# Attention loop regrouped into two-chunk rounds, with paired-head score matmuls, one stacked query tile per quad, and early x and weight loads

A Trainium2 kernel in Tile, reviewed for correctness before it was run.

## The reference

~~~python
import numpy as np
import jax
import jax.numpy as jnp
def _softmax(x, axis=-1):
    return jax.nn.softmax(x, axis=axis)
def _gelu(x):
    return jax.nn.gelu(x, approximate=True)
def _silu(x):
    return jax.nn.silu(x)
def _sigmoid(x):
    return jax.nn.sigmoid(x)
def _layernorm(x, axis=-1, eps=1e-05):
    m = jnp.mean(x, axis=axis, keepdims=True)
    v = jnp.var(x, axis=axis, keepdims=True)
    return (x - m) / jnp.sqrt(v + eps)
def _scatter_add(tgt, idx, src, axis=0):
    return tgt.at[idx].add(src)
def _segment_sum(src, seg, n):
    return jax.ops.segment_sum(src, seg, n)
kernel_name = 'mk_seq_preln_d1_jaxref_r4_3aadac'
def setup_inputs(seed: int=0):
    np.random.seed(seed)
    _w = jnp.asarray
    def _L0_attn_setup():
        import jax, jax.numpy as jnp
        import numpy as np
        B, S, D = (4, 256, 512)
        H, G = (16, 2)
        HD = D // H
        def rotate_half(x):
            x1, x2 = (x[..., :x.shape[-1] // 2], x[..., x.shape[-1] // 2:])
            return jnp.concatenate([-x2, x1], axis=-1)
        key = jax.random.key(seed)
        ks = jax.random.split(key, 9)
        scale = 0.02
        return {'x': jax.random.normal(ks[0], (B, S, D), jnp.float32), 'wq': jax.random.normal(ks[1], (D, D), jnp.float32) * scale, 'bq': jnp.zeros((D,), jnp.float32), 'wk': jax.random.normal(ks[2], (D, G * HD), jnp.float32) * scale, 'bk': jnp.zeros((G * HD,), jnp.float32), 'wv': jax.random.normal(ks[3], (D, G * HD), jnp.float32) * scale, 'bv': jnp.zeros((G * HD,), jnp.float32), 'wo': jax.random.normal(ks[4], (D, D), jnp.float32) * scale, 'bo': jnp.zeros((D,), jnp.float32)}
    _L0_attn_in = _L0_attn_setup()
    def _L0_ffn_setup():
        import jax, jax.numpy as jnp
        import numpy as np
        E4M3_MAX = 448.0
        def _quant_e4m3(t):
            amax = jnp.max(jnp.abs(t)).astype(jnp.float32)
            scale = jnp.maximum(amax / E4M3_MAX, 1e-12)
            fp8 = (t.astype(jnp.float32) / scale).astype(jnp.float8_e4m3fn)
            return (fp8, scale)
        def _scaled_mm(a_fp8, b_fp8, sa, sb):
            acc = jnp.matmul(a_fp8.astype(jnp.float32), b_fp8.astype(jnp.float32))
            return (acc * (sa * sb)).astype(jnp.bfloat16)
        key = jax.random.key(seed)
        k1, k2 = jax.random.split(key)
        x = jax.random.normal(k1, (4, 512, 512), dtype=jnp.bfloat16)
        weight = (jax.random.normal(k2, (512, 512), dtype=jnp.bfloat16) * 0.02).astype(jnp.bfloat16)
        return {'x': x, 'weight': weight}
    _L0_ffn_in = _L0_ffn_setup()
    _d = {'L0_attn_x': _L0_attn_in['x'], 'L0_attn_wq': _L0_attn_in['wq'], 'L0_attn_bq': _L0_attn_in['bq'], 'L0_attn_wk': _L0_attn_in['wk'], 'L0_attn_bk': _L0_attn_in['bk'], 'L0_attn_wv': _L0_attn_in['wv'], 'L0_attn_bv': _L0_attn_in['bv'], 'L0_attn_wo': _L0_attn_in['wo'], 'L0_attn_bo': _L0_attn_in['bo'], 'L0_ffn_weight': _L0_ffn_in['weight']}
    _x0 = _d['L0_attn_x']
    _d['L0_attn_x'] = jax.random.normal(jax.random.fold_in(jax.random.key(seed), 1), (2, 2048, 512), dtype=_x0.dtype)
    del _x0
    return _d
def reference(L0_attn_x, L0_attn_wq, L0_attn_bq, L0_attn_wk, L0_attn_bk, L0_attn_wv, L0_attn_bv, L0_attn_wo, L0_attn_bo, L0_ffn_weight):
    def _L0_attn_ref(x, wq, bq, wk, bk, wv, bv, wo, bo):
        import jax, jax.numpy as jnp
        import numpy as np
        B, S, D = (4, 256, 512)
        H, G = (16, 2)
        HD = D // H
        def rotate_half(x):
            x1, x2 = (x[..., :x.shape[-1] // 2], x[..., x.shape[-1] // 2:])
            return jnp.concatenate([-x2, x1], axis=-1)
        b, s, d = x.shape
        hd = HD
        q = (x @ wq + bq).reshape(b, s, H, hd)
        k = (x @ wk + bk).reshape(b, s, G, hd)
        v = (x @ wv + bv).reshape(b, s, G, hd)
        inv_freq = 1.0 / 2500 ** (jnp.arange(0, hd, 2, dtype=jnp.float32) / hd)
        t = jnp.arange(s, dtype=jnp.float32)
        freqs = jnp.outer(t, inv_freq)
        freqs = jnp.concatenate([freqs, freqs], -1)
        sin = jnp.sin(freqs)[:, None, :]
        cos = jnp.cos(freqs)[:, None, :]
        q = q * cos + rotate_half(q) * sin
        q = q * hd ** (-0.5)
        k = k * cos + rotate_half(k) * sin
        reps = H // G
        k_exp = jnp.repeat(k, reps, axis=2)
        v_exp = jnp.repeat(v, reps, axis=2)
        scores = jnp.einsum('bqhd,bkhd->bhqk', q, k_exp) * hd ** (-0.5)
        attn = jax.nn.softmax(scores, axis=-1)
        out = jnp.einsum('bhqk,bkhd->bqhd', attn, v_exp).reshape(b, s, d)
        return out @ wo + bo
    def _L0_ffn_ref(x, weight):
        import jax, jax.numpy as jnp
        import numpy as np
        E4M3_MAX = 448.0
        def _quant_e4m3(t):
            amax = jnp.max(jnp.abs(t)).astype(jnp.float32)
            scale = jnp.maximum(amax / E4M3_MAX, 1e-12)
            fp8 = (t.astype(jnp.float32) / scale).astype(jnp.float8_e4m3fn)
            return (fp8, scale)
        def _scaled_mm(a_fp8, b_fp8, sa, sb):
            acc = jnp.matmul(a_fp8.astype(jnp.float32), b_fp8.astype(jnp.float32))
            return (acc * (sa * sb)).astype(jnp.bfloat16)
        w_fp8, w_scale = _quant_e4m3(weight)
        x2d = x.reshape(-1, x.shape[-1])
        x_fp8, x_scale = _quant_e4m3(x2d)
        out2d = _scaled_mm(x_fp8, w_fp8.T, x_scale, w_scale)
        return out2d.reshape(*x.shape[:-1], out2d.shape[-1])
    x = L0_attn_x
    x = x + _L0_attn_ref(_layernorm(x, axis=-1), L0_attn_wq, L0_attn_bq, L0_attn_wk, L0_attn_bk, L0_attn_wv, L0_attn_bv, L0_attn_wo, L0_attn_bo)
    x = x + _L0_ffn_ref(_layernorm(x, axis=-1), L0_ffn_weight)
    return x
_drawn_inputs = setup_inputs
def setup_inputs(seed=0):
    import zlib
    import numpy as np
    out = dict(_drawn_inputs(seed))
    spreads = {'L0_attn_bq': (0.0, 0.8),
     'L0_attn_bk': (0.0, 0.8),
     'L0_attn_bv': (0.0, 0.1),
     'L0_attn_bo': (0.0, 0.1)}
    factors = {'L0_attn_wq': 8.0, 'L0_attn_wk': 8.0, 'L0_attn_wv': 8.0}
    for name, (base, spread) in spreads.items():
        noise = np.random.default_rng([zlib.crc32(name.encode()), seed]).standard_normal(out[name].shape)
        drawn = base * np.exp(spread * noise) if base else spread * noise
        out[name] = jnp.asarray(drawn.astype(out[name].dtype))
    for name, factor in factors.items():
        out[name] = (out[name] * factor).astype(out[name].dtype)
    return out
~~~

## The kernel before

This version passed the check below.

~~~python
from contextlib import ExitStack
import concourse.bass as bass
import concourse.tile as tile
from concourse import bass_isa, mybir
from concourse._compat import with_exitstack
from concourse.masks import make_identity
F32 = mybir.dt.float32
F32R = mybir.dt.float32r
BF16 = mybir.dt.bfloat16
U32 = mybir.dt.uint32
AF = mybir.ActivationFunctionType
ALU = mybir.AluOpType
AX = mybir.AxisListType
P = 128
HEADS = 16
GROUPS = 2
HD = 32
TB = 512
NT = TB // P
EPS = 1e-5
E4M3_MAX = 448.0
@with_exitstack
def preln_attn_fp8_ffn_kernel(
    ctx: ExitStack,
    tc: tile.TileContext,
    x: bass.AP,
    wq: bass.AP,
    bq: bass.AP,
    wk: bass.AP,
    bk: bass.AP,
    wv: bass.AP,
    bv: bass.AP,
    wo: bass.AP,
    bo: bass.AP,
    w_ffn: bass.AP,
    cos_t: bass.AP,
    sin_t: bass.AP,
    rot_t: bass.AP,
    out: bass.AP,
):
    nc = tc.nc
    B, S, D = x.shape
    NB = S // TB
    NTS = S // P
    NKB = S // TB
    DC = D // P
    NBLK = B * NB
    QUADS = HEADS // 4
    KD = GROUPS * HD
    SCALE = 1.0 / HD
    HB = 256
    HT = HB // P
    HALVES = TB // HB
    ROUND = 4
    ROUNDS = NTS // ROUND
    LEAD = 3
    const = ctx.enter_context(tc.tile_pool(name="const", bufs=1))
    xpool = ctx.enter_context(tc.tile_pool(name="x", bufs=2))
    keys = ctx.enter_context(tc.tile_pool(name="keys", bufs=1))
    wide = ctx.enter_context(tc.tile_pool(name="wide", bufs=1))
    ppool = ctx.enter_context(tc.tile_pool(name="p", bufs=8))
    papool = ctx.enter_context(tc.tile_pool(name="pa", bufs=3))
    w2 = ctx.enter_context(tc.tile_pool(name="w2", bufs=6))
    cs = ctx.enter_context(tc.tile_pool(name="cs", bufs=1))
    small = ctx.enter_context(tc.tile_pool(name="small", bufs=4))
    dram = ctx.enter_context(tc.tile_pool(name="dram", bufs=1, space=bass.MemoryType.DRAM))
    ps_t = ctx.enter_context(tc.tile_pool(name="ps_t", bufs=1, space=bass.MemoryType.PSUM))
    ps_s = ctx.enter_context(tc.tile_pool(name="ps_s", bufs=2, space=bass.MemoryType.PSUM))
    ps_av = ctx.enter_context(tc.tile_pool(name="ps_av", bufs=1, space=bass.MemoryType.PSUM))
    ps_work = ctx.enter_context(tc.tile_pool(name="ps_work", bufs=1, space=bass.MemoryType.PSUM))
    def t2(name, dtype=F32):
        return w2.tile([P, TB], dtype, tag="w2", name=name)
    spread = [0]
    def bank(name, dtype=F32):
        shape = [P, TB * 4 // mybir.dt.size(dtype)] if dtype != F32 else [P, TB]
        if attending[0]:
            return ps_work.tile(shape, dtype, tag="work", name=name)
        spread[0] += 1
        kind = spread[0] % 4
        if kind < 2:
            return ps_t.tile([P, TB], F32, tag="EO"[kind], name=name)
        if kind == 2:
            return ps_work.tile([P, TB], F32, tag="work", name=name)
        return ps_av.tile([P, TB], F32, tag="av", name=name)
    attending = [False]
    x_in = x.rearrange("b (n t p) d -> (b n) p t d", t=NT, p=P)
    y_out = out.rearrange("b (n t p) d -> (b n) p t d", t=NT, p=P)
    def load_x(n, name):
        t = xpool.tile([P, NT, D], F32, tag="x", name=f"x_{name}_{n}")
        nc.sync.dma_start(t, x_in[n])
        return t
    x0 = load_x(0, "kv")
    wk_sb = const.tile([P, DC, KD], F32, tag="wk", name="wk_sb")
    nc.scalar.dma_start(wk_sb, wk.rearrange("(c p) n -> p c n", p=P))
    wv_sb = const.tile([P, DC, KD], F32, tag="wv", name="wv_sb")
    nc.scalar.dma_start(wv_sb, wv.rearrange("(c p) n -> p c n", p=P))
    rot_sb = const.tile([P, P], F32, tag="rot", name="rot_sb")
    nc.scalar.dma_start(rot_sb, rot_t)
    wq_sb = const.tile([P, DC, D], F32, tag="wq", name="wq_sb")
    nc.scalar.dma_start(wq_sb, wq.rearrange("(c p) n -> p c n", p=P))
    bq_sb = const.tile([P, DC], F32, tag="bq", name="bq_sb")
    bk_sb = const.tile([KD, 1], F32, tag="bk", name="bk_sb")
    with nc.allow_non_contiguous_dma(reason="biases onto partitions"):
        nc.scalar.dma_start(bq_sb, bq.rearrange("(c p) -> p c", p=P))
        nc.scalar.dma_start(bk_sb, bk.rearrange("(p o) -> p o", o=1))
    bv_sb = const.tile([P, KD], F32, tag="bv", name="bv_sb")
    nc.scalar.dma_start(bv_sb, bv.partition_broadcast(P))
    wo_sb = const.tile([P, DC, D], F32, tag="wo", name="wo_sb")
    nc.scalar.dma_start(wo_sb, wo.rearrange("(c p) n -> p c n", p=P))
    bo_sb = const.tile([P, D], F32, tag="bo", name="bo_sb")
    nc.scalar.dma_start(bo_sb, bo.partition_broadcast(P))
    ident = const.tile([P, P], F32, tag="ident", name="ident")
    make_identity(nc, ident)
    ident_bf = const.tile([P, P], BF16, tag="ident_bf", name="ident_bf")
    nc.vector.tensor_copy(ident_bf, ident)
    neg_half = const.tile([P, NT], F32, tag="neg_half", name="neg_half")
    nc.gpsimd.memset(neg_half, -0.5)
    ones = const.tile([P, HD], F32, tag="ones", name="ones")
    nc.gpsimd.memset(ones, 1.0)
    sel = const.tile([P, 4, P], F32R, tag="sel", name="sel")
    nc.gpsimd.memset(sel.bitcast(F32), 0.0)
    for j in range(4):
        nc.gpsimd.memset(sel[j * HD : j * HD + 2, j, :].bitcast(F32), -1.0)
    mrow = const.tile([P, HB], F32R, tag="mrow", name="mrow")
    nc.gpsimd.memset(mrow.bitcast(F32), 0.0)
    def layernorm_stats(src, mean, rstd, name):
        stats = small.tile([P, NT, 6], F32, tag="stats", name=f"stats_{name}")
        mv = small.tile([P, NT, 2], F32, tag="mv", name=f"mv_{name}")
        for i in range(NT):
            nc.vector.bn_stats(stats[:, i, :], src[:, i, :])
            nc.vector.bn_aggr(mv[:, i, :], stats[:, i, :])
            if i % 2:
                yield
        var = small.tile([P, NT], F32, tag="var", name=f"var_{name}")
        nc.vector.tensor_scalar(var, mv[:, :, 1], EPS, None, ALU.add)
        nc.vector.tensor_copy(mean, mv[:, :, 0])
        nc.gpsimd.tensor_tensor(rstd, var, neg_half, ALU.pow)
    def quantized_scale(amax, scale, inv):
        whole = small.tile([P, 1], F32, tag="whole", name="whole")
        nc.gpsimd.partition_all_reduce(whole, amax, P, bass_isa.ReduceOp.max)
        nc.vector.tensor_scalar(scale, whole, 1.0 / E4M3_MAX, 1e-12, ALU.mult, ALU.max)
        nc.vector.reciprocal(inv, scale)
    def round_e4m3(dst, v, magic):
        nc.vector.tensor_scalar(
            magic.bitcast(U32), v.bitcast(U32), 0x7F800000, None, ALU.bitwise_and
        )
        nc.vector.tensor_scalar(magic, magic, 2.0**-6, 1.5 * 2.0**20, ALU.max, ALU.mult)
        nc.gpsimd.tensor_tensor(v, v, magic, ALU.add)
        nc.vector.tensor_tensor(dst, v, magic, ALU.subtract)
    def halves(src, rows, name):
        hi = t2(f"hi_{name}", F32R)
        lo = t2(f"lo_{name}", F32R)
        nc.scalar.copy(hi[:rows], src)
        nc.gpsimd.tensor_tensor(lo[:rows], src, hi[:rows].bitcast(F32), ALU.subtract)
        return hi, lo
    mean1 = const.tile([P, NBLK, NT], F32, tag="mean1", name="mean1")
    rstd1 = const.tile([P, NBLK, NT], F32, tag="rstd1", name="rstd1")
    def load_tables(n):
        blk = n % NB
        csb = cs.tile([P, 2, TB], F32, tag="cs", name=f"cs_{n}")
        nc.sync.dma_start(csb[:, 0, :], cos_t[:, blk * TB : (blk + 1) * TB])
        nc.sync.dma_start(csb[:, 1, :], sin_t[:, blk * TB : (blk + 1) * TB])
        return csb
    def normalized(n, xt, xnT, name):
        def normalize(i):
            xn = t2(f"xn_{name}_{i}")
            nc.vector.tensor_scalar(
                xn,
                xt[:, i, :],
                mean1[:, n, i : i + 1],
                rstd1[:, n, i : i + 1],
                ALU.subtract,
                ALU.mult,
            )
            return xn
        xn = normalize(0)
        yield
        for i in range(NT):
            ahead = normalize(i + 1) if i + 1 < NT else None
            tp = bank(f"tp_{name}_{i}")
            for c in range(DC):
                nc.tensor.transpose(tp[:, c * P : (c + 1) * P], xn[:, c * P : (c + 1) * P], ident)
            nc.scalar.copy(
                xnT[:, :, i * P : (i + 1) * P], tp.rearrange("p (c t) -> p c t", c=DC)
            )
            xn = ahead
            yield
    def product(dst, lhs, rhs):
        for c in range(DC):
            nc.tensor.matmul(dst, lhs(c), rhs(c), start=(c == 0), stop=(c == DC - 1))
            if c < DC - 1:
                yield
    def rope(dst, src, bias, rows, csb, name):
        q = t2(f"q_{name}")
        nc.scalar.activation(q[:rows], src[:rows], AF.Identity, bias=bias)
        yield
        r = bank(f"r_{name}")
        nc.tensor.matmul(r[:rows], rot_sb[:rows, :rows], q[:rows], start=True, stop=True)
        u = t2(f"u_{name}")
        nc.vector.tensor_tensor(u[:rows], r[:rows], csb[:rows, 1, :], ALU.mult)
        nc.gpsimd.tensor_tensor(q[:rows], q[:rows], csb[:rows, 0, :], ALU.mult)
        nc.gpsimd.tensor_tensor(dst, u[:rows], q[:rows], ALU.add)
        yield
    kS, dkS, kS_far, dkS_far, vX = {}, {}, {}, {}, {}
    kx = const.tile([KD, HB + TB], F32, tag="kx", name="kx")
    def key_tile(what, b, g):
        return keys.tile([P, S], F32R, tag=f"{what}{g}", name=f"{what}_{b}_{g}")
    for g in range(GROUPS):
        kS[0, g] = key_tile("kS", 0, g)
        dkS[0, g] = key_tile("dkS", 0, g)
        for b in range(1, B):
            for what, far in (("kS", kS_far), ("dkS", dkS_far)):
                far[b, g] = dram.tile(
                    [P, S], F32, tag=f"{what}_far_{b}_{g}", name=f"{what}_far_{b}_{g}"
                )
    def fetch_keys(what, b, g):
        near, far = (kS, kS_far) if what == "kS" else (dkS, dkS_far)
        near[b, g] = key_tile(what, b, g)
        nc.sync.dma_start(near[b, g].bitcast(F32), far[b, g])
    def project_kv(n, xt=None):
        b, blk = divmod(n, NB)
        if xt is None:
            xt = load_x(n, "kv")
            yield
            yield
        csb = load_tables(n)
        yield from layernorm_stats(xt, mean1[:, n, :], rstd1[:, n, :], f"1_{n}")
        yield
        xnT = wide.tile([P, DC, TB], F32, tag="xnT", name=f"xnT_kv_{n}")
        yield from normalized(n, xt, xnT, f"kv_{n}")
        if b not in vX:
            vX[b] = wide.tile([P, NTS, GROUPS, HD], F32, tag="vX", name=f"vX_{b}", bufs=2)
        pk = bank(f"pk_{n}")
        yield from product(pk[:KD], lambda c: wk_sb[:, c, :], lambda c: xnT[:, c, :])
        if blk == 0:
            nc.gpsimd.memset(kx[:, :HB], 0.0)
        else:
            nc.gpsimd.tensor_copy(kx[:, :HB], kx[:, TB:])
        yield from rope(kx[:, HB:], pk, bk_sb, KD, csb, f"k_{n}")
        for i in range(NT):
            pv = bank(f"pv_{n}_{i}")
            for c in range(DC):
                nc.tensor.matmul(
                    pv[:, :KD],
                    xnT[:, c, i * P : (i + 1) * P],
                    wv_sb[:, c, :],
                    start=(c == 0),
                    stop=(c == DC - 1),
                )
            nc.vector.tensor_tensor(
                vX[b][:, blk * NT + i, :, :],
                pv[:, :KD].rearrange("p (g d) -> p g d", g=GROUPS),
                bv_sb.rearrange("p (g d) -> p g d", g=GROUPS),
                ALU.add,
            )
            yield
        cols = slice(blk * TB, (blk + 1) * TB)
        for what, near, far in (("k", kS, kS_far), ("dk", dkS, dkS_far)):
            if what == "k":
                src = kx[:, HB:]
            else:
                src = t2(f"dk_{n}")[:KD]
                nc.gpsimd.tensor_tensor(src, kx[:, HB:], kx[:, :TB], ALU.subtract)
            hi, lo = halves(src, KD, f"{what}_{n}")
            for g in range(GROUPS):
                for r in range(4):
                    part = (lo if r >= 2 else hi)[g * HD : (g + 1) * HD, :].bitcast(F32)
                    rows = slice(r * HD, (r + 1) * HD)
                    if b == 0:
                        nc.sync.dma_start(near[b, g][rows, cols].bitcast(F32), part)
                    else:
                        nc.sync.dma_start(far[b, g][rows, cols], part)
            yield
    q_raw = {}
    def project_q(n):
        xt = load_x(n, "q")
        csb = load_tables(n)
        yield
        yield
        xnT = wide.tile([P, DC, TB], F32, tag="xnT", name=f"xnT_q_{n}")
        yield from normalized(n, xt, xnT, f"q_{n}")
        q = wide.tile([P, QUADS, TB], F32, tag="q", name=f"q_{n}", bufs=2)
        for m in range(QUADS):
            pq = bank(f"pq_{n}_{m}")
            yield from product(
                pq, lambda c, m=m: wq_sb[:, c, m * P : (m + 1) * P], lambda c: xnT[:, c, :]
            )
            yield from rope(q[:, m, :], pq, bq_sb[:, m : m + 1], P, csb, f"q_{n}_{m}")
        q_raw[n] = q
    quads = [(n, quad) for n in range(NBLK) for quad in range(QUADS)]
    units = [(k, half) for k in range(len(quads)) for half in range(HALVES)]
    qst = {}
    def stack_queries(k):
        n, quad = quads[k]
        hi, lo = halves(q_raw[n][:, quad, :], P, f"q_{n}_{quad}")
        qst[k] = []
        for j in range(4):
            t = wide.tile([P, TB], F32R, tag=f"qst{j}", name=f"qst_{k}_{j}", bufs=2)
            for r in range(4):
                part = (lo if r % 2 else hi)[j * HD : (j + 1) * HD, :].bitcast(F32)
                nc.sync.dma_start(t[r * HD : (r + 1) * HD, :].bitcast(F32), part)
            qst[k].append(t)
    def batch(k):
        return quads[k][0] // NB
    def group(k):
        return quads[k][1] // (QUADS // GROUPS)
    def scores_for_maxima():
        for u, (k, half) in enumerate(units):
            part = small.tile([P, HT, 4, NKB], F32, tag="part", name=f"part_{u}", bufs=3)
            for i in range(HT):
                for kb in range(NKB):
                    for j in range(4):
                        s = ps_s.tile([P, TB], F32, tag="s", name=f"s_{u}_{i}_{kb}_{j}")
                        at = (half * HT + i) * P
                        nc.tensor.matmul(
                            s,
                            qst[k][j][:, at : at + P],
                            kS[batch(k), group(k)][:, kb * TB : (kb + 1) * TB],
                            start=True,
                            stop=True,
                        )
                        nc.vector.tensor_reduce(part[:, i, j, kb : kb + 1], s, AX.X, ALU.max)
                        if j == 1:
                            yield u
                    if (i, kb) == (HT - 1, NKB - 1):
                        mview = mrow.rearrange("p (i j r) -> p i j r", i=HT, j=4)
                        mx = small.tile([P, HT, 4], F32, tag="mx", name=f"mx_{u}")
                        nc.vector.tensor_reduce(mx, part, AX.X, ALU.max)
                        nc.vector.tensor_copy(mview[:, :, :, 0], mx)
                        nc.vector.tensor_tensor(
                            mview[:, :, :, 1], mx, mview[:, :, :, 0].bitcast(F32), ALU.subtract
                        )
                    yield u
    maxima = {}
    def gather_maxima(u):
        tp = ps_s.tile([P, TB], F32, tag="s", name=f"mtp_{u}")
        for i in range(HT):
            nc.tensor.transpose(
                tp[:, i * P : (i + 1) * P], mrow[:, i * P : (i + 1) * P].bitcast(F32), ident
            )
        mT = wide.tile([P, HB], F32R, tag="mT", name=f"mT_{u}")
        nc.scalar.copy(mT, tp[:, :HB])
        maxima[u] = mT
    mean2 = const.tile([P, NBLK, NT], F32, tag="mean2", name="mean2")
    rstd2 = const.tile([P, NBLK, NT], F32, tag="rstd2", name="rstd2")
    amax2 = const.tile([P, NBLK * NT], F32, tag="amax2", name="amax2")
    y_far = [
        dram.tile([P, NT, D], F32, tag=f"y_far_{n}", name=f"y_far_{n}") for n in range(NBLK)
    ]
    def finish_block(n, attn):
        xt = load_x(n, "res")
        for _ in range(2):
            yield
        for i in range(NT):
            nc.gpsimd.tensor_tensor(xt[:, i, :], xt[:, i, :], bo_sb, ALU.add)
            po = bank(f"po_{n}_{i}")
            yield from product(
                po, lambda c, i=i: attn[:, c, i * P : (i + 1) * P], lambda c: wo_sb[:, c, :]
            )
            nc.vector.tensor_tensor(xt[:, i, :], po, xt[:, i, :], ALU.add)
            yield
        nc.sync.dma_start(y_far[n], xt)
        yield from layernorm_stats(xt, mean2[:, n, :], rstd2[:, n, :], f"2_{n}")
        yield
        for i in range(NT):
            t = t2(f"xn2_{n}_{i}")
            nc.vector.tensor_scalar(
                t,
                xt[:, i, :],
                mean2[:, n, i : i + 1],
                rstd2[:, n, i : i + 1],
                ALU.subtract,
                ALU.mult,
            )
            nc.vector.tensor_reduce(
                amax2[:, n * NT + i : n * NT + i + 1], t, AX.X, ALU.max, apply_absolute_value=True
            )
            yield
    w_scale = const.tile([P, 1], F32, tag="w_scale", name="w_scale")
    wT = const.tile([P, DC, D], BF16, tag="wT", name="wT")
    def prepare_weight():
        w_all = xpool.tile([P, DC, D], BF16, tag="x", name="w_ffn")
        w = [w_all[:, o, :] for o in range(DC)]
        wmax = small.tile([P, DC], F32, tag="wmax", name="wmax")
        nc.sync.dma_start(w_all, w_ffn.rearrange("(c p) k -> p c k", p=P))
        yield
        yield
        for o in range(DC):
            nc.vector.tensor_reduce(
                wmax[:, o : o + 1], w[o], AX.X, ALU.max, apply_absolute_value=True
            )
            yield
        wmax1 = small.tile([P, 1], F32, tag="wmax1", name="wmax1")
        nc.vector.tensor_reduce(wmax1, wmax, AX.X, ALU.max)
        inv = const.tile([P, 1], F32, tag="winv", name="winv")
        quantized_scale(wmax1, w_scale, inv)
        yield
        for o in range(DC):
            v = t2(f"w_scaled_{o}")
            nc.vector.tensor_scalar(v, w[o], inv, None, ALU.mult)
            magic = t2(f"w_magic_{o}")
            round_e4m3(w[o], v, magic)
            yield
            yield
            tp = ps_work.tile([P, DC, P], BF16, tag="work", name=f"wtp_{o}")
            for c in range(DC):
                nc.tensor.transpose(tp[:, c, :], w[o][:, c * P : (c + 1) * P], ident_bf)
            nc.scalar.copy(wT[:, :, o * P : (o + 1) * P], tp)
            yield
    def run(steps):
        for _ in steps:
            pass
    run(project_kv(0, x0))
    run(project_q(0))
    stack_queries(0)
    for n in range(1, NB):
        run(project_kv(n))
    stack_queries(1)
    scores = scores_for_maxima()
    for _ in range(HT * NKB * 2):
        next(scores)
    gather_maxima(0)
    attending[0] = True
    queue = []
    attn_of = {}
    def work():
        while queue:
            try:
                next(queue[0])
                return
            except StopIteration:
                queue.pop(0)
    def enqueue(u):
        k, half = units[u]
        n, quad = quads[k]
        if half == 0 and quad == 0:
            if n + 1 < NBLK:
                queue.append(project_q(n + 1))
            if NB + n < NBLK:
                queue.append(project_kv(NB + n))
            if n == NB:
                queue.append(prepare_weight())
        if half == 0:
            if k + 1 < len(quads) and k + 1 not in qst:
                while quads[k + 1][0] not in q_raw:
                    work()
                stack_queries(k + 1)
            b = batch(k)
            if b + 1 < B and n == (b + 1) * NB - 1:
                if quad == 2:
                    fetch_keys("kS", b + 1, 0)
                    fetch_keys("dkS", b + 1, 0)
            if b > 0 and n == b * NB and quad == 0:
                fetch_keys("kS", b, 1)
                fetch_keys("dkS", b, 1)
    finishing = []
    def finish_heads(u, avs):
        k, half = units[u]
        n, quad = quads[k]
        both = w2.tile([P, 2, HB], F32, tag="w2", name=f"both_{u}")
        nc.scalar.copy(both, avs)
        yield
        for c in range(HB // P):
            piece = both[:, 1, c * P : (c + 1) * P]
            nc.vector.reciprocal(piece, piece)
            yield
        nc.gpsimd.tensor_tensor(
            attn_of[n][:, quad, half * HB : (half + 1) * HB], both[:, 0, :], both[:, 1, :], ALU.mult
        )
        if quad == QUADS - 1 and half == HALVES - 1:
            queue.append(finish_block(n, attn_of.pop(n)))
    def step_finishing():
        for f in list(finishing):
            if next(f, "end") == "end":
                finishing.remove(f)
    def columns(u, chunks, probs, pairs, avs):
        k, half = units[u]
        for kc, p in zip(chunks, probs):
            for j in range(4):
                nc.tensor.matmul(
                    avs[j * HD : (j + 1) * HD, 0, :],
                    vX[batch(k)][:, kc, group(k), :],
                    p[:, j, :],
                    start=(kc == 0),
                    stop=(kc == NTS - 1),
                    tile_position=(0, j * HD),
                    skip_group_check=True,
                )
        for i, pa in enumerate(pairs):
            for j in range(4):
                nc.tensor.matmul(
                    avs[j * HD : (j + 1) * HD, 1, :],
                    ones,
                    pa[:, j, :],
                    start=False,
                    stop=(chunks[-1] == NTS - 1 and i == len(pairs) - 1),
                    tile_position=(0, j * HD),
                    skip_group_check=True,
                )
    def add_pair(u, kc, a, b):
        pa = papool.tile([P, 4, HB], F32, tag="pa", name=f"pa_{u}_{kc}")
        nc.gpsimd.tensor_tensor(pa, a, b, ALU.add)
        return pa
    def close_round(before):
        u, r, chunks, probs, pairs = before
        if r == 0:
            avs_of[u] = ps_av.tile([P, 2, HB], F32, tag="av", name=f"avs_{u}")
        columns(u, chunks, probs, pairs, avs_of[u])
        if r == ROUNDS - 1:
            f = finish_heads(u, avs_of.pop(u))
            next(f)
            finishing.append(f)
    avs_of = {}
    before = None
    with tc.manual_schedule():
        for _ in range(LEAD):
            next(scores)
        for u, (k, half) in enumerate(units):
            n, quad = quads[k]
            if half == 0 and quad == 0:
                attn_of[n] = wide.tile(
                    [P, QUADS, TB], F32, tag="attn", name=f"attn_{n}", bufs=2
                )
            enqueue(u)
            banks = [
                ps_t.tile([P, 4, HB], F32, tag="EO"[parity], name=f"T_{u}_{parity}")
                for parity in range(2)
            ]
            for r in range(ROUNDS):
                chunks = list(range(r * ROUND, (r + 1) * ROUND))
                probs, pairs = [], []
                for slot, kc in enumerate(chunks):
                    T = banks[kc % 2]
                    if kc < 2:
                        for j in range(4):
                            nc.tensor.matmul(
                                T[:, j, :],
                                sel[:, j, :],
                                maxima[u],
                                start=(j % 2 == 0),
                                stop=True,
                                skip_group_check=True,
                            )
                    for j in range(4):
                        nc.tensor.matmul(
                            T[:, j, :],
                            dkS[batch(k), group(k)][:, kc * P : (kc + 1) * P],
                            qst[k][j][:, half * HB : (half + 1) * HB],
                            start=False,
                            stop=True,
                            skip_group_check=True,
                        )
                    p = ppool.tile([P, 4, HB], F32, tag="p", name=f"p_{u}_{kc}")
                    nc.scalar.activation(p, T, AF.Exp, scale=SCALE)
                    probs.append(p)
                    next(scores, None)
                    step_finishing()
                    if slot == 1:
                        pairs.append(add_pair(u, kc, *probs[:2]))
                    if slot in (1, 2) or (slot == 3 and n < NB):
                        work()
                    if r == ROUNDS - 1 and slot == 3 and u + 1 < len(units):
                        gather_maxima(u + 1)
                if before is not None:
                    close_round(before)
                pairs.append(add_pair(u, kc, *probs[2:]))
                before = (u, r, chunks, probs, pairs)
        close_round(before)
        while finishing:
            step_finishing()
        while queue:
            work()
    xmax = small.tile([P, 1], F32, tag="xmax", name="xmax")
    nc.vector.tensor_reduce(xmax, amax2, AX.X, ALU.max)
    x_scale = small.tile([P, 1], F32, tag="x_scale", name="x_scale")
    x_inv = small.tile([P, 1], F32, tag="x_inv", name="x_inv")
    quantized_scale(xmax, x_scale, x_inv)
    y_scale = small.tile([P, 1], F32, tag="y_scale", name="y_scale")
    nc.vector.tensor_tensor(y_scale, x_scale, w_scale, ALU.mult)
    for n in range(NBLK):
        yt = wide.tile([P, NT, D], F32, tag="attn", name=f"y_{n}", bufs=2)
        nc.sync.dma_start(yt, y_far[n])
        for half in range(NT // 2):
            v = ppool.tile([P, 2, D], F32, tag="p", name=f"v8_{n}_{half}")
            magic = ppool.tile([P, 2, D], F32, tag="p", name=f"magic_{n}_{half}")
            xq = ppool.tile([P, 2, D], BF16, tag="p", name=f"xq_{n}_{half}")
            for h in range(2):
                i = 2 * half + h
                nc.vector.tensor_scalar(
                    v[:, h, :],
                    yt[:, i, :],
                    mean2[:, n, i : i + 1],
                    rstd2[:, n, i : i + 1],
                    ALU.subtract,
                    ALU.mult,
                )
            nc.vector.tensor_scalar(v, v, x_inv, None, ALU.mult)
            round_e4m3(xq, v, magic)
            for h in range(2):
                i = 2 * half + h
                tp = ps_s.tile([P, DC, P], BF16, tag="s", name=f"xtp_{n}_{i}")
                for c in range(DC):
                    nc.tensor.transpose(tp[:, c, :], xq[:, h, c * P : (c + 1) * P], ident_bf)
                xqT = w2.tile([P, DC, P], BF16, tag="w2", name=f"xqT_{n}_{i}")
                nc.scalar.copy(xqT, tp)
                py = ps_t.tile([P, D], F32, tag="EO"[i % 2], name=f"py_{n}_{i}")
                for c in range(DC):
                    nc.tensor.matmul(
                        py, xqT[:, c, :], wT[:, c, :], start=(c == 0), stop=(c == DC - 1)
                    )
                y = w2.tile([P, D], BF16, tag="w2", name=f"y_{n}_{i}")
                nc.scalar.activation(y, py, AF.Copy, scale=y_scale)
                nc.gpsimd.tensor_tensor(yt[:, i, :], yt[:, i, :], y, ALU.add)
        nc.sync.dma_start(y_out[n], yt)
_INS = [
    "L0_attn_x",
    "L0_attn_wq",
    "L0_attn_bq",
    "L0_attn_wk",
    "L0_attn_bk",
    "L0_attn_wv",
    "L0_attn_bv",
    "L0_attn_wo",
    "L0_attn_bo",
    "L0_ffn_weight",
]
_OUTS = [((2, 2048, 512), "float32")]
def _tables(seq):
    import numpy as np
    exponent = np.arange(0, HD, 2, dtype=np.float32) / np.float32(HD)
    inv_freq = np.float32(1.0) / np.power(np.float64(2500), exponent).astype(np.float32)
    freqs = np.outer(inv_freq, np.arange(seq, dtype=np.float32)).astype(np.float32)
    freqs = np.tile(freqs, (P // (HD // 2), 1))
    rot = np.zeros((P, P), np.float32)
    for m in range(P):
        lower = m % HD < HD // 2
        rot[m + HD // 2 if lower else m - HD // 2, m] = -1.0 if lower else 1.0
    return {"cos": np.cos(freqs), "sin": np.sin(freqs), "rot": rot}
def kernel(**inputs):
    import numpy as _np
    import concourse.bacc as _bacc
    import concourse.tile as _tile
    from concourse import mybir as _mybir
    from concourse.bass_utils import run_bass_kernel_spmd as _run
    nc = _bacc.Bacc("TRN2", target_bir_lowering=False, num_devices=1)
    arrays, args = {}, []
    given = {name: inputs[name] for name in _INS}
    given.update(_tables(inputs["L0_attn_x"].shape[1]))
    for name, a in given.items():
        a = _np.ascontiguousarray(a)
        arrays[f"in_{name}_dram"] = a
        args.append(nc.dram_tensor(f"in_{name}_dram", a.shape, _mybir.dt.from_np(a.dtype), kind="ExternalInput").ap())
    for i, (shape, dtype) in enumerate(_OUTS):
        dt = _mybir.dt.from_np(_np.dtype(dtype))
        args.append(nc.dram_tensor(f"out_{i}_dram", shape, dt, kind="ExternalOutput").ap())
    with _tile.TileContext(nc) as tc:
        preln_attn_fp8_ffn_kernel(tc, *args)
    r = _run(nc, [arrays], core_ids=[0])
    return r.results[0]["out_0_dram"]
~~~

## The change

The change halves the attention round to two key chunks and folds each pair of heads into one 512-column accumulating matmul, which needs the four stacked query tiles merged into one `[P, 4, TB]` tile. Loads of x and of the FFN weight move out of the background generators into `enqueue`, so that data is in SBUF before a generator needs it. A third x buffer pays for this and two probability buffers are given up. Background work is re-paced to the shorter rounds, and the small maxima updates move from VectorE to ScalarE and GpSimd.

~~~diff
--- before.py
+++ after.py
@@ -50,16 +50,16 @@
     SCALE = 1.0 / HD
     HB = 256
     HT = HB // P
     HALVES = TB // HB
-    ROUND = 4
+    ROUND = 2
     ROUNDS = NTS // ROUND
-    LEAD = 3
+    LEAD = 4
     const = ctx.enter_context(tc.tile_pool(name="const", bufs=1))
-    xpool = ctx.enter_context(tc.tile_pool(name="x", bufs=2))
+    xpool = ctx.enter_context(tc.tile_pool(name="x", bufs=3))
     keys = ctx.enter_context(tc.tile_pool(name="keys", bufs=1))
     wide = ctx.enter_context(tc.tile_pool(name="wide", bufs=1))
-    ppool = ctx.enter_context(tc.tile_pool(name="p", bufs=8))
+    ppool = ctx.enter_context(tc.tile_pool(name="p", bufs=6))
     papool = ctx.enter_context(tc.tile_pool(name="pa", bufs=3))
     w2 = ctx.enter_context(tc.tile_pool(name="w2", bufs=6))
     cs = ctx.enter_context(tc.tile_pool(name="cs", bufs=1))
     small = ctx.enter_context(tc.tile_pool(name="small", bufs=4))
@@ -216,14 +216,10 @@
     def fetch_keys(what, b, g):
         near, far = (kS, kS_far) if what == "kS" else (dkS, dkS_far)
         near[b, g] = key_tile(what, b, g)
         nc.sync.dma_start(near[b, g].bitcast(F32), far[b, g])
-    def project_kv(n, xt=None):
+    def project_kv(n, xt):
         b, blk = divmod(n, NB)
-        if xt is None:
-            xt = load_x(n, "kv")
-            yield
-            yield
         csb = load_tables(n)
         yield from layernorm_stats(xt, mean1[:, n, :], rstd1[:, n, :], f"1_{n}")
         yield
         xnT = wide.tile([P, DC, TB], F32, tag="xnT", name=f"xnT_kv_{n}")
@@ -271,12 +267,10 @@
                     else:
                         nc.sync.dma_start(far[b, g][rows, cols], part)
             yield
     q_raw = {}
-    def project_q(n):
-        xt = load_x(n, "q")
+    def project_q(n, xt):
         csb = load_tables(n)
-        yield
         yield
         xnT = wide.tile([P, DC, TB], F32, tag="xnT", name=f"xnT_q_{n}")
         yield from normalized(n, xt, xnT, f"q_{n}")
         q = wide.tile([P, QUADS, TB], F32, tag="q", name=f"q_{n}", bufs=2)
@@ -292,15 +286,13 @@
     qst = {}
     def stack_queries(k):
         n, quad = quads[k]
         hi, lo = halves(q_raw[n][:, quad, :], P, f"q_{n}_{quad}")
-        qst[k] = []
+        qst[k] = wide.tile([P, 4, TB], F32R, tag="qst", name=f"qst_{k}", bufs=2)
         for j in range(4):
-            t = wide.tile([P, TB], F32R, tag=f"qst{j}", name=f"qst_{k}_{j}", bufs=2)
             for r in range(4):
                 part = (lo if r % 2 else hi)[j * HD : (j + 1) * HD, :].bitcast(F32)
-                nc.sync.dma_start(t[r * HD : (r + 1) * HD, :].bitcast(F32), part)
-            qst[k].append(t)
+                nc.sync.dma_start(qst[k][r * HD : (r + 1) * HD, j, :].bitcast(F32), part)
     def batch(k):
         return quads[k][0] // NB
     def group(k):
         return quads[k][1] // (QUADS // GROUPS)
@@ -313,9 +305,9 @@
                         s = ps_s.tile([P, TB], F32, tag="s", name=f"s_{u}_{i}_{kb}_{j}")
                         at = (half * HT + i) * P
                         nc.tensor.matmul(
                             s,
-                            qst[k][j][:, at : at + P],
+                            qst[k][:, j, at : at + P],
                             kS[batch(k), group(k)][:, kb * TB : (kb + 1) * TB],
                             start=True,
                             stop=True,
                         )
@@ -325,10 +317,10 @@
                     if (i, kb) == (HT - 1, NKB - 1):
                         mview = mrow.rearrange("p (i j r) -> p i j r", i=HT, j=4)
                         mx = small.tile([P, HT, 4], F32, tag="mx", name=f"mx_{u}")
                         nc.vector.tensor_reduce(mx, part, AX.X, ALU.max)
-                        nc.vector.tensor_copy(mview[:, :, :, 0], mx)
-                        nc.vector.tensor_tensor(
+                        nc.scalar.copy(mview[:, :, :, 0], mx)
+                        nc.gpsimd.tensor_tensor(
                             mview[:, :, :, 1], mx, mview[:, :, :, 0].bitcast(F32), ALU.subtract
                         )
                     yield u
     maxima = {}
@@ -346,12 +338,9 @@
     amax2 = const.tile([P, NBLK * NT], F32, tag="amax2", name="amax2")
     y_far = [
         dram.tile([P, NT, D], F32, tag=f"y_far_{n}", name=f"y_far_{n}") for n in range(NBLK)
     ]
-    def finish_block(n, attn):
-        xt = load_x(n, "res")
-        for _ in range(2):
-            yield
+    def finish_block(n, xt, attn):
         for i in range(NT):
             nc.gpsimd.tensor_tensor(xt[:, i, :], xt[:, i, :], bo_sb, ALU.add)
             po = bank(f"po_{n}_{i}")
             yield from product(
@@ -377,15 +366,11 @@
             )
             yield
     w_scale = const.tile([P, 1], F32, tag="w_scale", name="w_scale")
     wT = const.tile([P, DC, D], BF16, tag="wT", name="wT")
-    def prepare_weight():
-        w_all = xpool.tile([P, DC, D], BF16, tag="x", name="w_ffn")
+    def prepare_weight(w_all):
         w = [w_all[:, o, :] for o in range(DC)]
         wmax = small.tile([P, DC], F32, tag="wmax", name="wmax")
-        nc.sync.dma_start(w_all, w_ffn.rearrange("(c p) k -> p c k", p=P))
-        yield
-        yield
         for o in range(DC):
             nc.vector.tensor_reduce(
                 wmax[:, o : o + 1], w[o], AX.X, ALU.max, apply_absolute_value=True
             )
@@ -410,12 +395,12 @@
     def run(steps):
         for _ in steps:
             pass
     run(project_kv(0, x0))
-    run(project_q(0))
+    run(project_q(0, x0))
     stack_queries(0)
     for n in range(1, NB):
-        run(project_kv(n))
+        run(project_kv(n, load_x(n, "kv")))
     stack_queries(1)
     scores = scores_for_maxima()
     for _ in range(HT * NKB * 2):
         next(scores)
@@ -429,18 +414,25 @@
                 next(queue[0])
                 return
             except StopIteration:
                 queue.pop(0)
+    x_res = {}
     def enqueue(u):
         k, half = units[u]
         n, quad = quads[k]
         if half == 0 and quad == 0:
             if n + 1 < NBLK:
-                queue.append(project_q(n + 1))
+                queue.append(project_q(n + 1, load_x(n + 1, "q")))
+            if n > 0:
+                x_res[n - 1] = load_x(n - 1, "res")
             if NB + n < NBLK:
-                queue.append(project_kv(NB + n))
+                queue.append(project_kv(NB + n, load_x(NB + n, "kv")))
             if n == NB:
-                queue.append(prepare_weight())
+                w_all = xpool.tile([P, DC, D], BF16, tag="x", name="w_ffn")
+                nc.sync.dma_start(w_all, w_ffn.rearrange("(c p) k -> p c k", p=P))
+                queue.append(prepare_weight(w_all))
+        if u == len(units) - 1:
+            x_res[n] = load_x(n, "res")
         if half == 0:
             if k + 1 < len(quads) and k + 1 not in qst:
                 while quads[k + 1][0] not in q_raw:
                     work()
@@ -467,9 +459,9 @@
         nc.gpsimd.tensor_tensor(
             attn_of[n][:, quad, half * HB : (half + 1) * HB], both[:, 0, :], both[:, 1, :], ALU.mult
         )
         if quad == QUADS - 1 and half == HALVES - 1:
-            queue.append(finish_block(n, attn_of.pop(n)))
+            queue.append(finish_block(n, x_res.pop(n), attn_of.pop(n)))
     def step_finishing():
         for f in list(finishing):
             if next(f, "end") == "end":
                 finishing.remove(f)
@@ -527,9 +519,10 @@
                 for parity in range(2)
             ]
             for r in range(ROUNDS):
                 chunks = list(range(r * ROUND, (r + 1) * ROUND))
-                probs, pairs = [], []
+                probs = []
+                next(scores, None)
                 for slot, kc in enumerate(chunks):
                     T = banks[kc % 2]
                     if kc < 2:
                         for j in range(4):
@@ -540,31 +533,31 @@
                                 start=(j % 2 == 0),
                                 stop=True,
                                 skip_group_check=True,
                             )
-                    for j in range(4):
+                    for j in range(0, 4, 2):
                         nc.tensor.matmul(
-                            T[:, j, :],
+                            T[:, j : j + 2, :],
                             dkS[batch(k), group(k)][:, kc * P : (kc + 1) * P],
-                            qst[k][j][:, half * HB : (half + 1) * HB],
+                            qst[k][:, j : j + 2, half * HB : (half + 1) * HB],
                             start=False,
                             stop=True,
                             skip_group_check=True,
                         )
                     p = ppool.tile([P, 4, HB], F32, tag="p", name=f"p_{u}_{kc}")
                     nc.scalar.activation(p, T, AF.Exp, scale=SCALE)
                     probs.append(p)
-                    next(scores, None)
-                    step_finishing()
-                    if slot == 1:
-                        pairs.append(add_pair(u, kc, *probs[:2]))
-                    if slot in (1, 2) or (slot == 3 and n < NB):
+                    if slot == 0:
+                        step_finishing()
                         work()
-                    if r == ROUNDS - 1 and slot == 3 and u + 1 < len(units):
-                        gather_maxima(u + 1)
+                pairs = [add_pair(u, r, *probs)]
+                if r == ROUNDS - 1 and u + 1 < len(units):
+                    gather_maxima(u + 1)
+                next(scores, None)
+                if n < NB and r % 4 == 1:
+                    work()
                 if before is not None:
                     close_round(before)
-                pairs.append(add_pair(u, kc, *probs[2:]))
                 before = (u, r, chunks, probs, pairs)
         close_round(before)
         while finishing:
             step_finishing()
~~~

## The check

The check is the build for the chip, then a run in the instruction-level simulator with its race detector on. The run must end, and the outputs must be finite and agree with the reference within bounds. The ways it can end:

A. it passes
B. a data race: two accesses to the same memory (SBUF, PSUM or DRAM) that nothing orders, a PSUM bank conflict among them
C. a semaphore race: a wait that different increments can meet, or an increment or clear that is not ordered with a wait and can change what the wait sees
D. deadlock or hang: instructions wait on each other for ever, whether the build finds the cycle, the simulator stops, or the run times out
E. NaN or inf turns up in an output or on the way
F. wrong values: finite, but they differ from the reference by more than the check allows
G. a read of memory that was never written or still holds another tile's data, or an access out of bounds
H. the build refuses the kernel: no space, an operand or instruction that the hardware rules do not allow, or a check of the builder such as low-precision accumulation
I. the chip stops the program with an error

## The review, before the run

**Space.** The x pool grows by one 8 KiB slot per partition and `p` loses two 4 KiB slots. `qst` goes from 4 tags × 2 × 2 KiB to 2 × 8 KiB. The total is unchanged. PSUM stays at eight banks: E and O two each, `s` two, `av` one, `work` one.

**Paired matmul.** `T[:, j : j + 2, :]` is 512 fp32 columns, exactly one bank for j = 0 and j = 2. The stationary `dkS` slice does not depend on j. The `sel` matmuls keep `start=(j % 2 == 0)`, one clear per bank, before any accumulation. By the Trainium skill's page "PSUM — Partial Sum Buffer", `start` clears bits over the bank and the quadrants written, so this order is safe.

**AV accumulation.** Round 0 still begins with kc = 0, which opens each quadrant. The `ones` matmuls follow it without a start. Safe.

**`p` and `pa` slots.** Two rounds are live at once: four `p` of six and two `pa` of three.

**Maxima.** Each unit needs 16 steps of `scores`, and each unit supplies 2 × 8 = 16. At `gather_maxima(u + 1)` the count is 16 + 4 + 16u + 15 = 16(u + 2) + 3. That is past unit u+1's write and short of unit u+2's. `mrow` is ordered by tracked dependencies, and the ScalarE/GpSimd split has the same form as `halves`.

**Query stacks.** `stack_queries(k + 1)` runs at the start of (k, 0). The score lead first reaches it in the last four steps of that unit. `qst_{k-1}` has no reader left by then.

**x slots.** The generators now yield 26 times (`project_q`), 19 (`project_kv`), 23 (`finish_block`) and 17 (`prepare_weight`).
- Blocks 1 to 3 need 68 steps and get 80, so all three slots are free at the next block.
- Block 4 needs 66 and gets 64. Two reads of `x_res_3` spill into block 5, which loads only two tiles, so three slots suffice.
- `x_res[n]` is loaded before `finish_heads` pops it, including at u = 63.

**Far keys: the place that deserves the least trust.** Batch 1 keys go to `kS_far` and `dkS_far` from `project_kv(4..7)`. `fetch_keys("kS", b + 1, 0)` brings them back at n = 3, quad 2, half 0, which is u = 28. No test there asks whether the producer has finished. Only the pace of `work()` puts the stores first in program order.

- Old pace: three calls per four-chunk round, 12 per unit, so 48 calls over units 24 to 27. `project_q(4)` took 27 and `project_kv(7)` took 21. The sum is 48, and the last step issues the `dk` stores. It fitted exactly.
- New pace: one call per round at `slot == 0`, plus one when `r % 4 == 1`. That is 8 + 2 = 10 per unit, so 40 calls. The generators need 26 + 19 = 45.

The queue is empty at u = 24, because block 2 spends 68 of its 80 calls. `project_q(4)` and `project_kv(7)` are therefore at its head. The forced `work()` loop before `stack_queries` does not help: at u = 28 it asks for block 3's queries, which already exist.

At u = 28 `project_kv(7)` has done 14 of its 19 steps, that is, the first `pv` tile. Its `k` and `dk` stores are steps 18 and 19.

The fetch therefore reads columns 1536 to 2047 of `kS_far[1, 0]` and `dkS_far[1, 0]` before anything has written them. Dependency tracking cannot repair this. In program order the read comes first, so the later store merely waits for the read. The accesses are ordered, so this is neither a race nor a deadlock.

Never-written memory is NaN in the simulator. `kS_1_0` and `dkS_1_0` carry it into unit 32's scores at kb = 3 and into the exponentials from kc = 12. From there it reaches batch 1's attention. Group 1's fetch at u = 32 comes after the stores and is sound.

The simulator may report the unwritten DRAM read itself (G) or the NaN that it yields (E). The NaN fill makes E somewhat likelier.

A 0.05, B 0.02, C 0.01, D 0.04, E 0.48, F 0.05, G 0.32, H 0.02, I 0.01.

Forecast: E.

## The result

The version produced NaN or inf.

~~~text
NonfiniteError: kS_far_1_0_140 has 65536 nan elements, 25%
~~~

## The repair

A later version passed the same check. Against the failing version:

~~~diff
--- before.py
+++ after.py
@@ -420,12 +420,12 @@
         k, half = units[u]
         n, quad = quads[k]
         if half == 0 and quad == 0:
+            if NB + n < NBLK:
+                queue.append(project_kv(NB + n, load_x(NB + n, "kv")))
             if n + 1 < NBLK:
                 queue.append(project_q(n + 1, load_x(n + 1, "q")))
             if n > 0:
                 x_res[n - 1] = load_x(n - 1, "res")
-            if NB + n < NBLK:
-                queue.append(project_kv(NB + n, load_x(NB + n, "kv")))
             if n == NB:
                 w_all = xpool.tile([P, DC, D], BF16, tag="x", name="w_ffn")
                 nc.sync.dma_start(w_all, w_ffn.rearrange("(c p) k -> p c k", p=P))
~~~

## Which parts matter

Each of these was run through the same check:

- only the part of the repair at lines 423 to 423 (from `if n + 1 < NBLK:`) of the failing version: deadlocked ("DeadlockException: Deadlock detected! / Tile x_res_1_6468 (needed by I-6469, InstDMACopy from kernel.py::90) is waiting for a slot of tag 'x' of pool 'x' (bufs=3); all of that tag's slots are held by x_kv_6_6464, x_q_3_6466, x_res_0_3646. / If the tiles on a line above must be live at the same time, raise bufs= for their tag or give some of them another tag.")

## Why

**Fault.** The batch 1 keys are written to DRAM by `project_kv(4)` to `project_kv(7)`. Group 0 is read back by `fetch_keys("kS", b + 1, 0)` and `fetch_keys("dkS", b + 1, 0)`. The guards are `n == (b + 1) * NB - 1` and `quad == 2`, inside `if half == 0`, so the fetch stands at u = 28. Nothing there asks whether the producer generator has issued its stores. Only the number of `work()` calls before u = 28, set against the steps queued up to those stores, decides that.

**Arithmetic.** Block 3 starts at u = 24. By the counts, block 2 spends 68 of its 80 calls, so the queue is then empty. `enqueue` appends `project_q(4)` first and `project_kv(7)` second. `finish_block(2)` comes behind both.
- `project_q` yields 1 + 5 + 20 = 26 times.
- `project_kv` yields 2 + 1 + 5 + 3 + 2 + 4 + 2 = 19 times. The `k` stores are issued in step 18 and the `dk` stores in step 19.
- Each unit of block 3 makes 8 calls at `slot == 0` and 2 more at `r % 4 == 1`. Units 24 to 27 make 40 calls.

The two generators need 45 calls. At u = 28 `project_kv(7)` has done 14 of 19 steps, so the fetch precedes its stores in program order. Before the change, 12 calls per unit gave 48, and the need was 27 + 21 = 48.

**The message.** `kS_far_1_0` is [128, 2048], or 262144 elements. One 512-column block is 65536 elements, which is 25%. That matches the single missing block, `project_kv(7)`. The `dkS_far` stores are missing by the same count, but the check stopped at the first tile.

**Repair.** It moves the `project_kv` append ahead of `project_q`. The call totals do not change, only the order. In block 3 the `k` and `dk` stores now fall at calls 18 and 19 of 40, before the fetch, and dependency tracking makes the fetch wait for them. `project_q(4)` takes its last step at call 45 and sets `q_raw[4]` on the next call. That entry is first needed at u = 30, after 60 calls. This removes the cause for these counts. The fetch still has no explicit guard, so another change of pace could bring the fault back (not run).

**The parts.** By the counts, the two added lines are what moves the stores ahead of the fetch. The removal of the old append is needed with them. The added lines alone queue `project_kv` twice per block, and that build deadlocked. In that version block 1 queues 19 + 26 + 19 = 64 steps ahead of `finish_block(0)`, which needs 23. With 80 calls, `finish_block(0)` has done 16 steps at u = 16.

In code order, `enqueue(16)` loads `x_kv_6`, then `x_q_3`, then `x_res_1`. The remaining users of `x_res_0` come later in code, among them `nc.sync.dma_start(y_far[n], xt)`, which belongs to step 17 and sits on the same sync queue as the load. The `x_res_1` load waits for one of three slots, held by `x_kv_6`, `x_q_3` and `x_res_0`. The store that `x_res_0` must still see stands behind that load. The readers of `x_kv_6` and `x_q_3` are also later in code. That alone need not deadlock: block 1's second `x_kv_5` load also meets three live tiles and is not the one reported. In block 2, if each engine keeps the order of the code, the last read of `x_kv_6` falls in u = 17, behind VectorE reductions of scores that need `qst[9]`, and the copies into `qst[9]` stand behind the blocked load on the sync queue.

**Not settled.** The partial build ended before any simulation, so it does not show whether the added lines alone clear the NaN. Removing the old append alone was not run. The paired matmuls, the merged `qst` tile, the pool sizes and the maxima engines all remain in the passing version, so none of them by itself makes the check fail.

## On a chip

Yes, by the order of the code: the fetch is issued before the stores, so a chip would load whatever those DRAM bytes held as one quarter of batch 1's group 0 keys, and unless those bytes happened to hold the right keys the outputs would be wrong, finite or not. No skill page says what unwritten DRAM holds, and nothing was run on a chip.

## The review in hindsight

The review was right on the cause and on the letter. The deciding step was to treat the fetch at u = 28 as ordered only by "the pace of `work()`" and then to count: "The generators need 26 + 19 = 45" against 40 calls. Comparing this with the old pace, where 48 calls met a need of 48, showed that the earlier version passed with no slack.

It also ruled out B and D for a sound reason: with the read first in program order, the later store merely waits for it. The predicted columns 1536 to 2047 match the 25% in the message exactly.

The one loose point was E against G, which it left at 0.48 to 0.32 and settled by the NaN fill. The tool named the DRAM tile itself, so the path it traced on through the scores and the attention was not needed for the failure.

## What to carry to other kernels

When background work is advanced a step at a time, a consumer at a fixed loop index with no guard of its own depends on the call budget and on what is queued ahead of its producer. After any change to round size, yields or call sites, count the steps up to the producer's store against the calls made before the consumer's read. Dependency tracking keeps program order, so it cannot repair a read that is emitted before its write. Queue the work with the earliest deadline first, and move its enqueue rather than add a second one, because duplicated work can exhaust buffer slots.
